# A change to a kernel

A Trainium2 kernel in raw Bass. Each change is traced through the code before it is run; then its result is given, and at the end why.

## The inputs

From the reference program:

~~~python
kernel_name = 'mk_flamingo_gated_d4_seqx_r4_1551c4'
~~~

The reference program's inputs, by name, type and shape:

~~~text
x: float32 [2, 1024, 256]
ctx_1024: float32 [2, 77, 256]
mask_BxS2_bf1: bool [2, 77]
g_xattn: float32 [4]
g_ffn: float32 [4]
L0_xattn_fm_w: float32 [16, 16]
L0_xattn_fm_b: float32 [16]
L0_xattn_fc_w: float32 [256, 512]
L0_xattn_fc_b: float32 [256]
L0_ffn_wg_red: float32 [16, 256]
L0_ffn_wg: float32 [8, 16]
L0_ffn_w1: float32 [8, 256, 1024]
L0_ffn_b1: float32 [8, 1024]
L0_ffn_w2: float32 [8, 1024, 256]
L0_ffn_b2: float32 [8, 256]
L1_xattn_W_lin: float32 [512, 256]
L1_xattn_b_lin: float32 [256]
L1_xattn_W_gate: float32 [512, 256]
L1_xattn_b_gate: float32 [256]
L1_ffn_gate_w: float32 [8, 256]
L1_ffn_w_gate: float32 [8, 256, 352]
L1_ffn_w_up: float32 [8, 256, 352]
L1_ffn_w_down: float32 [8, 352, 256]
L1_ffn_sw_gate: float32 [256, 352]
L1_ffn_sw_up: float32 [256, 352]
L1_ffn_sw_down: float32 [352, 256]
L1_ffn_shared_gate_w: float32 [1, 256]
L2_xattn_WQ: float32 [16, 256, 64]
L2_xattn_WK: float32 [16, 256, 64]
L2_xattn_WV: float32 [16, 256, 64]
L2_xattn_WO: float32 [1024, 256]
L2_ffn_w1: float32 [1024, 256]
L2_ffn_conv_w: float32 [1024, 1, 3]
L2_ffn_conv_b: float32 [1024]
L2_ffn_w2: float32 [256, 1024]
L3_xattn_g_x: float32 [256]
L3_xattn_b_x: float32 [256]
L3_xattn_g_l: float32 [256]
L3_xattn_b_l: float32 [256]
L3_xattn_Wq: float32 [256, 1024]
L3_xattn_Wkv: float32 [256, 2048]
L3_xattn_Wout: float32 [1024, 256]
L3_xattn_g_o: float32 [256]
L3_xattn_b_o: float32 [256]
L3_ffn_cn_w1: float32 [256, 256]
L3_ffn_cn_b1: float32 [256]
L3_ffn_cn_w2: float32 [256, 128]
L3_ffn_cn_b2: float32 [128]
L3_ffn_cn_w3: float32 [128, 64]
L3_ffn_cn_b3: float32 [64]
L3_ffn_cn_w4: float32 [64, 1]
L3_ffn_cn_b4: float32 [1]
L3_ffn_gc_w1: float32 [256, 128]
L3_ffn_gc_b1: float32 [128]
L3_ffn_gc_w2: float32 [128, 64]
L3_ffn_gc_b2: float32 [64]
L3_ffn_gc_w3: float32 [64, 1]
L3_ffn_gc_b3: float32 [1]
L3_ffn_adaptive_range: float32 [1]
~~~

## The kernel

This version passes the check below. Parts that the changes do not touch are left out, as marked.

~~~python
from contextlib import ExitStack
import numpy as np
import concourse.bass as bass
from concourse import mybir
F32 = mybir.dt.float32
BF16 = mybir.dt.bfloat16
U8 = mybir.dt.uint8
U32 = mybir.dt.uint32
ALU = mybir.AluOpType
ACT = mybir.ActivationFunctionType
AX = mybir.AxisListType
P = 128
B, S, D = 2, 1024, 256
T = B * S
NT = T // P
NB = T // 512
KD = D // P
# ... lines 18 to 40 left out
EPS_LN = 1e-5
ALL_STAGES = (0, 1, 2, 3, 4, 5, 6, 7)
def build(nc, A, out, stages=ALL_STAGES):
    ctx = ExitStack()
    with ctx:
        def sb(name, shape, dt=F32):
            return ctx.enter_context(nc.sbuf_tensor(name, shape, dt))
        def sem(name):
            return ctx.enter_context(nc.semaphore(name))
        X = sb("x_res", [P, NT, D])
        XN = sb("xn_tok", [P, NT, D])
        XNT = sb("xn_feat", [P, KD, T])
        CT = sb("ctx_feat", [P, KD, B * C])
        CX = sb("ctx_tok", [C, B, D])
        ident = sb("ident", [P, P])
        identb = sb("identb", [P, P], BF16)
        ones = sb("ones", [P, P])
        gates = sb("gates", [P, 8])
        tg = sb("tg", [P, 8])
        sgn = sb("sgn", [P, 4])
        lnst = sb("lnst", [P, NT, 6])
        lnmv = sb("lnmv", [P, NT, 2])
        lnve = sb("lnve", [P, NT])
        lnsd = sb("lnsd", [P, NT])
        lnrs = sb("lnrs", [P, NT])
        WE = sb("w_even", [P, 9216])
        WO = sb("w_odd", [P, 8192])
        AR = sb("arena", [P, 16384])
        small = sb("small", [P, 640])
# ... lines 70 to 72 left out
        PS = ctx.enter_context(nc.psum_tensor("ps", [P, 8, 512], F32))
        def cut(region, at, *shape, rows=P, dt=F32):
            n = int(np.prod(shape))
            words = n if dt == F32 else n // 2
            v = region[0:rows, at:at + words]
            if dt != F32:
                v = v.bitcast(dt)
            if len(shape) == 2:
                v = v.rearrange("p (a b) -> p a b", a=shape[0])
            if len(shape) == 3:
                v = v.rearrange("p (a b c) -> p a b c", a=shape[0], b=shape[1])
            return v
# ... lines 85 to 180 left out
        s6_z = [cut(AR, 14592 + 512 * i, 2, D) for i in range(2)]
# ... lines 182 to 186 left out
        s6_gb = cut(small, 400, 4, KD)
        s6_cm, s6_nm = cut(small, 420, 2, 2), cut(small, 424, 2, 2)
        s6_sm, s6_rc = cut(small, 428, 2, 4), cut(small, 436, 2, 4)
        psf = PS[:, :, :].rearrange("p a n -> p (a n)")
        s6_sc = [psf[:, 0:KV], psf[:, 5 * 512 - KV:5 * 512]]
        s6_main = [psf[:, 0:S], psf[:, 3 * 512:3 * 512 + S]]
        at2 = PS[:, 2, 0:C]
        s6_both = bass.AP(tensor=at2.tensor, offset=at2.offset, ap=[at2.ap[0], [512 - C, 2], [1, C]])
# ... lines 195 to 211 stand in the diff
        s7_gh1 = cut(small, 520, B)
        s7_gh2 = cut(small, 524, B)
# ... lines 214 to 219 stand in the diff
        const_in = sem("const_in")
        stage_end = sem("stage_end")
        memset_done = sem("memset_done")
# ... lines 223 to 225 left out
        w_in = [sem(f"w{s}_in") for s in range(8)]
        ln_var, ln_std, ln_xn = sem("ln_var"), sem("ln_std"), sem("ln_xn")
        ln_tr, ln_fa, ln_fv = sem("ln_tr"), sem("ln_fa"), sem("ln_fv")
# ... lines 229 to 252 left out
        a6_rb, o6_mm, o6_z, o6_sd = sem("a6_rb"), sem("o6_mm"), sem("o6_z"), sem("o6_sd")
        z6_in, m6_sb, g6_sb, x6_b = sem("z6_in"), sem("m6_sb"), sem("g6_sb"), sem("x6_b")
        q5_n, q5_s, q5_w, q5_b = sem("q5_n"), sem("q5_s"), sem("q5_w"), sem("q5_b")
# ... lines 256 to 261 stand in the diff
        left = {"ps_sel": s1n > 0, "ps_mm": s1n > 0, "pos_sb": s1n > 0, "xs_out": 16 * NT * (s1n > 0), "tx_mm": s1n, "tx_sb": s1n,
                "mu_mm": 8 * s1n, "mu_act": 8 * s1n, "mu_sb": 0, "md_mm": SUB * s1n, "md_sb": SUB * s1n, "yg_in": 16 * NT * (s1n > 0)}
        for nm, v in left.items():
            per[nm, 1] = per[nm, 3] = sem(nm)
            base[nm, 1], base[nm, 3] = 0, int(v)
        for nm, each in (("xs_in", 16), ("ys_out", 16)):
            for i in range(2):
                per[nm, 1, i] = per[nm, 3, i] = sem(f"{nm}{i}")
                base[nm, 1, i], base[nm, 3, i] = 0, each * ((s1n + 1 - i) // 2)
# ... lines 271 to 275 left out
        def meet(eng, s):
            eng.drain().then_inc(stage_end, 1)
            eng.wait_ge(stage_end, 4 * ends[s])
        ln_no = {}
# ... lines 280 to 283 left out
        xn_no, m = {}, 0
# ... lines 285 to 288 left out
        tr_no, n = {}, 0
# ... lines 290 to 294 left out
        up_base = {1: 0, 3: E0 * NB if 1 in stages else 0}
        dn_base = {1: 0, 3: NT if 1 in stages else 0}
        NU = 128
        t6_no, t6_sb, done = {}, {}, {"act": 0, "dve": 0}
        for u in range(NU + 2):
            batch = [(4, u - 2)] if u >= 2 else []
            batch += [(i, u - 1) for i in range(4)] if 1 <= u <= NU else []
            batch += [("r", (u - 2) // 2)] if u % 2 == 0 and u >= 2 else []
            for key in batch:
                eng = "dve" if key[0] in (2, 3) else "act"
# ... lines 305 to 310 stand in the diff
            def ld(dst, src, s):
                sp.dma_start(dst, src).then_inc(s, 16)
            for b in range(4):
                ld(X[:, 4 * b:4 * b + 4, :], A["x"].rearrange("(t p) d -> p t d", p=P)[:, 4 * b:4 * b + 4, :], const_in)
            ld(ident[:, :], A["c_ident"], const_in)
            ld(ones[:, :], A["c_ones"], const_in)
# ... lines 317 to 319 left out
            ld(sgn[:, :], A["c_sgn"], const_in)
            def before(s):
                i = stages.index(s)
                if i >= 2:
                    sp.wait_ge(stage_end, 4 * (i - 1))
            def now(s):
                i = stages.index(s)
                if i >= 1:
                    sp.wait_ge(stage_end, 4 * i)
            def vo_trip(s):
# ... lines 330 to 332 left out
                for u in range(4):
                    b, half = u // 2, u % 2
                    sp.wait_ge(vo_sb, B * H * a + 8 * (u + 1))
                    sp.dma_start(vo_dram[a, b, 8 * half:8 * half + 8].rearrange("h c d -> c h d"),
                                 vt[:, u % 2]).then_inc(vo_out[u], 16)
                for u in range(4):
                    sp.wait_ge(vo_out[u], 16 * (a + 1))
                for b in range(B):
                    flat = vo_dram[a, b].rearrange("h c d -> (h c) d")
                    sp.dma_start(VO[:, b, 0:NF - 1], flat[0:(NF - 1) * P].rearrange("(f p) d -> p f d", p=P)).then_inc(vo_in, 16)
                    sp.dma_start(VO[0:FL, b, NF - 1], flat[(NF - 1) * P:HC]).then_inc(vo_in, 16)
            def expert_tiles(st):
                top = 1 if st == 1 else 2
                n_up = HID0 // P if st == 1 else 3
                def rows(i):
                    if i >= 2:
                        sp.wait_ge(per["tx_mm", st], base["tx_mm", st] + i - 1)
                    ld(mx_x[st][i % 2], xs_dram[st][i * TS:(i + 1) * TS].rearrange("(j p) d -> p j d", p=P), per["xs_in", st, i % 2])
                sp.wait_ge(per["pos_sb", st], base["pos_sb", st] + 1)
                nb = WBUF[st]
                for i in range(SLOTS[st]):
                    q = i % nb
                    if i >= nb:
                        rows(i - nb + 3)
                        up = "mu_act" if st == 1 else "mu_mm"
                        sp.wait_ge(per[up, st], base[up, st] + n_up * (i - nb + 1))
                    elif st == 3 and i == nb - 1:
                        sp.wait_ge(dn_mm, dn_base[3] + NT)
# ... lines 361 to 367 left out
                    if i >= nb:
                        sp.wait_ge(per["md_mm", st], base["md_mm", st] + SUB * (i - nb + 1))
# ... lines 370 to 374 left out
                    if i == 1:
                        sp.wait_ge(per["xs_out", st], base["xs_out", st] + 16 * NT * top)
# ... lines 377 to 382 left out
            for s in stages:
# ... lines 384 to 420 left out
                elif s == 5:
                    ld(s5_w1, A["s5_w1t"].rearrange("(k p) n -> p k n", p=P), w_in[5])
                    ld(s5_w2, A["s5_w2t"].rearrange("(m p) d -> p m d", p=P), w_in[5])
                    ld(s5_cw, A["s5_cw"], w_in[5])
                elif s == 6:
                    ld(s6_gb, A["s6_gb"], w_in[6])
                    ld(s6_mb, A["mask"], w_in[6])
                    ld(s6_gob, A["s6_gob"].partition_broadcast(P), w_in[6])
                    ld(s6_wq, A["s6_wq"].rearrange("(k p) n -> p k n", p=P), w_in[6])
                    ld(s6_wk, A["s6_wk"].rearrange("(k p) n -> p k n", p=P), w_in[6])
                    ld(s6_wv, A["s6_wv"].rearrange("(k p) n -> p k n", p=P), w_in[6])
                    ld(s6_wout, A["s6_wout"].rearrange("(c p) d -> p c d", p=P), w_in[6])
# ... lines 433 to 444 stand in the diff
        def _(pe):
            def mm(o, lhsT, rhs, start=True, stop=True, **kw):
                return pe.matmul(o, lhsT, rhs, start=start, stop=stop, **kw)
            def layer_norm(n, tr):
                for g in range(4):
                    pe.wait_ge(ln_xn, NT * xn_no[n] + 4 * g + 4)
                    for k in range(KD):
                        for j in range(4):
                            last = pe.transpose(PS[:, 2 * g + k, j * P:(j + 1) * P], XN[:, 4 * g + j, k * P:(k + 1) * P], ident[:, :])
                        last.then_inc(ln_tr, 1)
                pe.wait_ge(ln_fa, 4 * (tr + 1))
                pe.wait_ge(ln_fv, 4 * (tr + 1))
            def attention(s, score):
# ... lines 458 to 463 left out
                for t in range(NT + 3):
# ... lines 465 to 479 left out
                    if t >= 3:
# ... lines 481 to 487 left out
                        if s == 4 and u == 4:
                            pe.wait_ge(q5_n, 1)
                            mm(PS[:, 7, D:D + 2], ones[:, :], s5_n[:, 0:2]).then_inc(q5_s, 1)
# ... lines 491 to 494 left out
            def stage0():
# ... lines 496 to 498 left out
                for g in range(NG):
                    for tb in range(NB):
                        if n >= 8:
                            pe.wait_ge(prep_sb, n - 7)
                        mm(PS[:, n % 8, :], s0_bd[:, g % 2], XNT[:, g // 2, tb * 512:(tb + 1) * 512]).then_inc(prep_mm, 1)
# ... lines 504 to 638 left out
            def stage3():
# ... lines 640 to 650 left out
                for i in range(NB + 1):
                    if i < NB:
                        tb = i
# ... lines 654 to 665 left out
                    if i >= 1:
                        tb = i - 1
# ... lines 668 to 707 left out
            def stage5():
                def rows_turn(t):
                    pe.wait_ge(q5_q, t + 1)
                    if t >= 2:
                        pe.wait_ge(q5_t, t - 1)
                    for k in range(KD):
                        last = pe.transpose(PS[:, 6 + t % 2, k * P:(k + 1) * P], XN[:, t, k * P:(k + 1) * P], ident[:, :])
                    last.then_inc(q5_tr, 1)
# ... lines 716 to 732 left out
                for i in range(NT + 3):
                    if i < 8:
                        hidden(8 + i)
                    if i < NT:
# ... lines 737 to 740 left out
                        bank = 0 if i > 8 and i % 2 else 4
# ... lines 742 to 744 left out
                    if 2 <= i < NT + 2:
# ... lines 746 to 749 left out
                        bank = PS[:, 6, :].bitcast(BF16)
# ... lines 751 to 761 left out
            def stage6():
# ... lines 763 to 811 left out
                def p_turn(u, i):
                    pe.wait_ge(a6_p, 2 * u + (1 if i < 2 else 2))
                    bank = bank_free((i, u))
# ... lines 815 to 819 left out
                def ctx_turn(u):
                    bank = bank_free((4, u))
                    pe.transpose(PS[0:C, bank, 0:P], s6_p[u % 2][0][:, S:KV], ident[:, :])
                    pe.transpose(PS[0:C, bank, P:2 * P], s6_p[u % 2][1][:, 0:C], ident[:, :]).then_inc(a6_tr, 1)
                def sums_turn(g):
                    pe.wait_ge(a6_rb, g + 1)
                    bank = bank_free(("r", g))
# ... lines 827 to 854 left out
                for u in range(NU + 5):
# ... lines 856 to 873 left out
                    if 1 <= u <= NU:
                        p_turn(u - 1, 2)
                        p_turn(u - 1, 3)
                    if even:
# ... lines 878 to 880 left out
                        if 2 <= u <= NU:
                            sums_turn((u - 2) // 2)
# ... lines 883 to 935 stand in the diff
                todo[s]()
                meet(pe, s)
        @block.scalar
        def _(act):
            chain = [0]
            def link(ins):
                chain[0] += 1
                ins.then_inc(act_chain, 1)
                act.wait_ge(act_chain, chain[0])
            def layer_norm(n, tr=None, gb=None):
                act.wait_ge(ln_var, n + 1)
                act.activation(lnsd[:, :], lnve[:, :], ACT.Sqrt).then_inc(ln_std, 1)
                if tr is None:
                    return
                for g in range(4):
                    act.wait_ge(ln_tr, 8 * tr + 2 * g + 1)
                    dst = XNT[:, 0, g * 512:(g + 1) * 512]
                    if gb is None:
                        act.activation(dst, PS[:, 2 * g, :], ACT.Copy).then_inc(ln_fa, 1)
                    else:
                        act.activation(dst, PS[:, 2 * g, :], ACT.Identity, bias=gb[:, 3, 0:1], scale=gb[:, 2, 0:1]).then_inc(ln_fa, 1)
            def attention(s, scale):
# ... lines 958 to 962 left out
                for t in range(NT + 2):
                    if t < NT:
                        act.wait_ge(at_sub, t0 + t + 1)
                        act.activation(pr[:, t % 3], pr[:, t % 3], ACT.Exp, scale=scale).then_inc(at_exp, 1)
                    if t >= 2:
# ... lines 968 to 971 left out
                        act.activation(pt[:, u % 2, 0:8 * P], PS[:, 4:6, :].rearrange("p a n -> p (a n)"), ACT.Copy).then_inc(at_pta, 1)
            def stage0():
# ... lines 974 to 976 left out
                for g in range(NG):
                    for tb in range(NB):
                        act.wait_ge(prep_mm, n + 1)
                        act.activation(s0_qf[:, g, tb * 512:(tb + 1) * 512], PS[:, n % 8, :], ACT.Exp, bias=s0_zb).then_inc(prep_sb, 1)
                        n += 1
                for g in range(NG):
                    act.wait_ge(prep_mm, n + 1)
                    act.activation(s0_kf[:, g, :], PS[:, n % 8, 0:B * C], ACT.Exp, bias=s0_zb).then_inc(prep_sb, 1)
                    n += 1
                attention(0, 1.0 / 16.0)
            def stage4():
                layer_norm(ln_no[4], tr_no[4])
                pb = 20 if 0 in stages else 0
                for n in range(16):
                    act.wait_ge(prep_mm, pb + n + 1)
                    act.activation((s4_kt, s4_vt)[n % 2][:, n // 2], PS[:, n % 8, 0:B * C], ACT.Copy).then_inc(prep_sb, 1)
                for u in range(B * H):
                    h, kc = divmod(u, KD)
                    act.wait_ge(prep_mm, pb + 16 + u + 1)
                    act.activation(s4_mk[:, :, kc, h * C:(h + 1) * C], PS[:, u % 4, 0:B * C].rearrange("p (b c) -> p b c", b=B), ACT.Copy).then_inc(prep_sb, 1)
                attention(4, DH ** -0.5)
            def stage1():
                layer_norm(ln_no[1], tr_no[1])
                act.wait_ge(gv_ss, 1)
                act.activation(s1_wgn[:, 1:2], s1_wgn[:, 0:1], ACT.Sqrt).then_inc(gv_n, 1)
                act.wait_ge(gt_mm, 4)
                act.activation(s1_xrt.rearrange("p (a n) -> p a n", a=4), PS[0:16, 0:4, :], ACT.Copy).then_inc(gt_sb, 1)
# ... lines 1004 to 1006 left out
                act.activation(s1_rwt.rearrange("p (a n) -> p a n", a=4), PS[0:E0, 0:4, :], ACT.Copy).then_inc(gt_sb, 1)
# ... lines 1008 to 1053 left out
            def stage5():
# ... lines 1055 to 1058 left out
                def rows_copy(t):
                    act.wait_ge(q5_tr, t + 1)
                    act.activation(XNT[:, :, t * P:(t + 1) * P], PS[:, 6 + t % 2, 0:D].rearrange("p (k n) -> p k n", k=KD), ACT.Copy).then_inc(q5_t, 1)
# ... lines 1062 to 1076 left out
                for i in range(NT + 3):
# ... lines 1078 to 1085 left out
                    if i < NT:
                        act.wait_ge(t5_c, i + 1)
                        bank = 0 if i > 8 and i % 2 else 4
                        ps = PS[:, bank:bank + 2, :].rearrange("p a n -> p (a n)")
                        act.activation(s5_q2f[i % 2], ps, ACT.Identity, bias=s5_mg, scale=s5_c2[:, i:i + 1]).then_inc(t5_f, 1)
                    if 1 <= i <= NT:
# ... lines 1092 to 1095 left out
                        act.activation(s5_q2[u % 2], s5_q2f[u % 2], ACT.Copy, bias=-MAGIC).then_inc(t5_q2, 1)
                    if i < 8:
                        silu(8 + i)
            def stage6():
                act.wait_ge(w_in[6], 16 * 7)
# ... lines 1101 to 1103 left out
                act.wait_ge(ln_var, n0 + 3)
                act.activation(lnsd[0:C, 0:B], lnve[0:C, 0:B], ACT.Sqrt).then_inc(ln_std, 1)
# ... lines 1106 to 1109 left out
                def piece(n, j):
                    act.wait_ge(c6_mm, 8 * n + j + 1)
                    bank = j if n == 0 else 7
# ... lines 1113 to 1130 left out
                for u in range(NU + 5):
                    even = u % 2 == 0
                    n, j = u // 8 + 1, u % 8
                    if 2 <= u < NU + 2:
                        v = u - 2
                        g, c0 = v // 2, (v % 2) * P
                        bank = turned((4, v))
# ... lines 1138 to 1140 left out
                    if 1 <= u <= NU:
                        v = u - 1
                        g, c0 = v // 2, (v % 2) * P
                        for i in range(2):
                            bank = turned((i, v))
                            if g >= 2:
                                act.wait_ge(a6_o, g - 1)
                            act.activation(s6_pt[g % 2][0][:, 4 * i:4 * i + 4, c0:c0 + P], PS[:, bank, :].rearrange("p (a n) -> p a n", a=4), ACT.Copy).then_inc(a6_pta, 1)
# ... lines 1149 to 1154 left out
                    if even:
                        if n < 16:
                            piece(n, j + 1)
                        if 2 <= u <= NU:
                            g = (u - 2) // 2
                            bank = turned(("r", g))
                            act.activation(s6_r[g % 2], PS[:, bank, 0:2 * P], ACT.Copy).then_inc(a6_pta, 1)
                        if u >= 4 and (u // 2 - 2) % 32 >= 28:
                            g = u // 2 - 2
                            t = 8 * (g // 32) + 2 * (g % 4)
# ... lines 1165 to 1199 stand in the diff
            for s in stages:
                todo[s]()
                meet(act, s)
        @block.gpsimd
        def _(pool):
            if 0 in stages:
                pool.memset(s0_kfb, 0.0).then_inc(memset_done, 1)
            pool.memset(zero[:, :], 0.0).then_inc(memset_done, 1)
            pool.wait_ge(memset_done, 2 if 0 in stages else 1)
# ... lines 1209 to 1212 left out
            def expert_tiles(st):
                top = 1 if st == 1 else 2
                pool.wait_ge(per["pos_sb", st], base["pos_sb", st] + 1)
# ... lines 1216 to 1220 left out
                for i in range(SLOTS[st]):
                    pool.wait_ge(per["md_sb", st], base["md_sb", st] + SUB * (i + 1))
                    pool.dma_start(ys_dram[st][i * TS:(i + 1) * TS].rearrange("(j p) d -> p j d", p=P), mx_y[st][i % 2]).then_inc(per["ys_out", st, i % 2], 16)
                pool.wait_ge(per["ys_out", st, 0], base["ys_out", st, 0] + 16 * ((SLOTS[st] + 1) // 2))
                pool.wait_ge(per["ys_out", st, 1], base["ys_out", st, 1] + 16 * (SLOTS[st] // 2))
# ... lines 1226 to 1230 left out
            for s in stages:
                if s in (1, 3):
                    expert_tiles(s)
                if s == 6:
# ... lines 1235 to 1237 left out
                    pool.wait_ge(ln_xn, NT * (xn_no[ln_no[6]] + 1))
                    pool.tensor_tensor(X[:, :, :], X[:, :, :], s6_gob[:, 1].unsqueeze(1).broadcast_to([P, NT, D]), ALU.add).then_inc(x6_b, 1)
                meet(pool, s)
        @block.vector
        def _(dve):
            chain = [0]
            def link(ins):
                chain[0] += 1
                ins.then_inc(dve_chain, 1)
                dve.wait_ge(dve_chain, chain[0])
            def layer_norm(n, tr=None, src=X, gb=None):
                for t in range(NT):
                    last = dve.bn_stats(lnst[:, t, :], src[:, t, :])
                link(last)
                for t in range(NT):
                    last = dve.bn_aggr(lnmv[:, t, :], lnst[:, t, :])
                link(last)
                dve.tensor_scalar(lnve[:, :], lnmv[:, :, 1], EPS_LN, None, ALU.add).then_inc(ln_var, 1)
                dve.wait_ge(ln_std, n + 1)
                link(dve.reciprocal(lnrs[:, :], lnsd[:, :]))
                for t in range(NT):
                    dve.tensor_scalar(XN[:, t, :], src[:, t, :], lnmv[:, t, 0:1], lnrs[:, t:t + 1], ALU.subtract, ALU.mult).then_inc(ln_xn, 1)
                if tr is None:
                    dve.wait_ge(ln_xn, NT * (xn_no[n] + 1))
                    return
                for g in range(4):
                    dve.wait_ge(ln_tr, 8 * tr + 2 * g + 2)
                    dst = XNT[:, 1, g * 512:(g + 1) * 512]
                    if gb is None:
                        dve.tensor_copy(dst, PS[:, 2 * g + 1, :]).then_inc(ln_fv, 1)
                    else:
                        dve.tensor_scalar(dst, PS[:, 2 * g + 1, :], gb[:, 2, 1:2], gb[:, 3, 1:2], ALU.mult, ALU.add).then_inc(ln_fv, 1)
# ... lines 1270 to 1551 left out
            def stage5():
# ... lines 1553 to 1588 left out
                for i in range(NT + 4):
# ... lines 1590 to 1594 left out
                    if i < NT:
                        bank = 0 if i > 8 and i % 2 else 4
# ... lines 1597 to 1600 left out
                        dve.reciprocal(s5_c2[:, i:i + 1], s5_m2[:, i:i + 1]).then_inc(t5_c, 1)
# ... lines 1602 to 1608 left out
            def stage6():
                dve.wait_ge(w_in[6], 16 * 7)
# ... lines 1611 to 1619 left out
                dve.tensor_scalar(lnve[0:C, 0:B], lnmv[0:C, 0:B, 1], EPS_LN, None, ALU.add).then_inc(ln_var, 1)
                link(dve.tensor_copy(s6_mbf, s6_mb))
                link(dve.tensor_scalar(s6_mbf, s6_mbf, -1.0, -NEG, ALU.add, ALU.mult))
                dve.wait_ge(ln_std, n0 + 3)
# ... lines 1624 to 1631 left out
                dve.tensor_scalar(s6_gob, s6_gob, tg[:, 3:4], None, ALU.mult).then_inc(g6_sb, 1)
                def piece(n, j):
                    dve.wait_ge(c6_mm, 8 * n + j + 1)
                    bank = j if n == 0 else 7
# ... lines 1636 to 1644 left out
                def normed(g):
# ... lines 1646 to 1653 left out
                    dve.tensor_scalar(lnve[:, t:t + 2], lnmv[:, t:t + 2, 1], EPS_LN, None, ALU.add)
                    for i in range(2):
                        last = dve.scalar_tensor_tensor(out=s6_z[g % 2][:, i], in0=PS[:, 7, i * D:(i + 1) * D], scalar=lnmv[:, t + i, 0:1],
                                                        in1=s6_gob[:, 0], op0=ALU.subtract, op1=ALU.mult)
                    last.then_inc(o6_z, 1)
                def added(g):
                    t = 8 * (g // 32) + 2 * (g % 4)
                    no = 4 * (g // 32) + g % 32 - 27
                    dve.wait_ge(x6_b, 1)
# ... lines 1663 to 1670 stand in the diff
                    even = u % 2 == 0
                    n, j = u // 8 + 1, u % 8
                    if even and 2 <= u <= NU:
                        g = (u - 2) // 2
                        dve.wait_ge(a6_p, 4 * g + 4)
                        link(dve.reciprocal(s6_rc[:, g % 2], s6_sm[:, g % 2]))
# ... lines 1677 to 1704 left out
                            dve.tensor_copy(s6_pt[g % 2][1][:, 4 * (i - 2):4 * (i - 2) + 4, c0:c0 + P], PS[:, 5 + t % 2, :].rearrange("p (a n) -> p a n", a=4)).then_inc(a6_ptv, 1)
                    if even and u >= 4 and (u // 2 - 2) % 32 >= 28:
                        normed(u // 2 - 2)
# ... lines 1708 to 1741 stand in the diff
            dve.tensor_copy(identb[:, :], ident[:, :])
            dve.tensor_copy(onesb[:, :], ones[:, :])
            for s in stages:
                todo[s]()
                meet(dve, s)
def layouts(i):
    f = {k: np.asarray(v) for k, v in i.items()}
    a = {}
    a["x"] = f["x"].reshape(T, D)
# ... lines 1751 to 1828 left out
~~~

## The check

Each version is built for the chip and then run in the instruction-level simulator with its race detector on. The run must end, and the outputs must be finite and agree with the reference within bounds. A version can fail by a data race, a semaphore race, a deadlock, NaN or inf, wrong values, a read of memory that it has not written, or a refusal by the build. The simulator fills memory that was never written with NaN and refuses most reads of bytes that still belong to an earlier tile.

## Change 1, to the kernel above

~~~diff
--- before.py
+++ after.py
@@ -195,17 +195,18 @@
         s7_w1 = cut(WO, 0, KD, D)
         s7_w2 = cut(WO, 512, KD, P)
         s7_w3 = cut(WO, 768, 64)
-        s7_w4 = cut(WO, 832, 1, rows=64)
-        s7_w4b = cut(WO, 840, P, rows=64)
+        s7_w4 = cut(WO, 832, 1)
+        s7_w4b = cut(WO, 840, P)
         s7_g1 = cut(WO, 1000, KD, P)
         s7_g2 = cut(WO, 1256, 64)
         s7_g3 = cut(WO, 1320, 1, rows=64)
         s7_g3b = cut(WO, 1328, P, rows=64)
         s7_b = cut(WO, 1500, 9)
+        s7_b3 = cut(WO, 1512, 9)
         s7_o = XNT
         s7_h1 = cut(AR, 0, KD, T)
         s7_h2 = cut(AR, 4096, T)
-        s7_h3 = cut(AR, 6144, T, rows=64)
+        s7_h3 = cut(AR, 6144, 2, 512)
         s7_c = cut(AR, 8192, T)
         s7_u = cut(AR, 10240, KD, 512)
         s7_mean = cut(small, 512, KD, B)
@@ -214,6 +215,7 @@
         s7_gf = cut(small, 528, B)
         s7_cb = cut(small, 532, B)
         s7_ar6 = cut(small, 536, 3)
+        s7_nb = cut(small, 320, NT)
         xs_dram = {st: nc.dram_tensor(f"expert_rows_in{st}", [SLOTS[st] * TS, D], F32).ap() for st in (1, 3)}
         ys_dram = {st: nc.dram_tensor(f"expert_rows_out{st}", [SLOTS[st] * TS, D], F32).ap() for st in (1, 3)}
         vo_dram = nc.dram_tensor("vo_rows", [2, B, H, C, D], F32).ap()
@@ -256,6 +258,7 @@
         cn6_x, cn6_tr, cn6_f, a6_pta, a6_ptv = sem("cn6_x"), sem("cn6_tr"), sem("cn6_f"), sem("a6_pta"), sem("a6_ptv")
         m7, gc7_mm, gc7, f7_tr, f7_add = sem("m7"), sem("gc7_mm"), sem("gc7"), sem("f7_tr"), sem("f7_add")
         n7_mm, n7_act, n7_dve = sem("n7_mm"), sem("n7_act"), sem("n7_dve")
+        xb7, nb7 = sem("xb7"), sem("nb7")
         out_done = sem("out_done")
         per, base = {}, {}
         s1n = SLOTS[1] if 1 in stages else 0
@@ -305,6 +308,16 @@
                 done[eng] += 1
                 t6_no[key] = len(t6_no)
                 t6_sb[t6_no[key]] = (eng, done[eng])
+        STEPS = 6
+        def n7(layer, s, i=0):
+            at = 4 + 9 * s
+            if layer == 1:
+                return i if s == 0 else at - 9 + (2, 4, 7, 8)[i]
+            if layer == 2:
+                return at + i
+            if layer == 3:
+                return at + (3 if s < STEPS - 1 else 2)
+            return at + (5 if s < STEPS - 1 else 3) + i
         block = ctx.enter_context(nc.Block())
         @block.sync
         def _(sp):
@@ -433,12 +446,13 @@
                 elif s == 7:
                     for dst, src in ((s7_w1, A["s7_w1"].rearrange("(k p) n -> p k n", p=P)),
                                      (s7_w2, A["s7_w2"].rearrange("(k p) n -> p k n", p=P)),
-                                     (s7_w3, A["s7_w3"]), (s7_w4, A["s7_w4"]),
+                                     (s7_w3, A["s7_w3"]), (s7_w4[0:64], A["s7_w4"]), (s7_w4[64:P], A["s7_w4"]),
+                                     (s7_b3[0:64], A["s7_b"][0:64]), (s7_b3[64:P], A["s7_b"][0:64]),
                                      (s7_g1, A["s7_g1"].rearrange("(k p) n -> p k n", p=P)),
                                      (s7_g2, A["s7_g2"]), (s7_g3, A["s7_g3"]), (s7_b, A["s7_b"])):
                         ld(dst, src, w_in[7])
-            sp.wait_ge(stage_end, 4 * len(stages))
             for b in range(4):
+                sp.wait_ge(f7_add, 2 * b + 2)
                 sp.dma_start(out.rearrange("(t p) d -> p t d", p=P)[:, 4 * b:4 * b + 4, :], X[:, 4 * b:4 * b + 4, :]).then_inc(out_done, 16)
             sp.wait_ge(out_done, 64)
         @block.tensor
@@ -883,53 +897,102 @@
                         if u >= 4 and (u // 2 - 2) % 32 >= 28:
                             project(u // 2 - 2)
             def stage7():
-                layer_norm(ln_no[7], tr_no[7])
-                pe.wait_ge(w_in[7], 16 * 8)
-                pe.wait_ge(m7, 1)
-                for k in range(KD):
-                    last = mm(PS[:, 0, 0:B], s7_g1[:, k], s7_mean[:, k], start=(k == 0), stop=(k == 1))
-                last.then_inc(gc7_mm, 1)
-                pe.wait_ge(gc7, 1)
-                mm(PS[0:64, 1, 0:B], s7_g2, s7_gh1).then_inc(gc7_mm, 1)
-                pe.wait_ge(gc7, 2)
-                mm(PS[:, 2, 0:B], s7_g3b, s7_gh2[0:64]).then_inc(gc7_mm, 1)
-                pe.wait_ge(gc7, 3)
-                n = 0
-                for cyc in range(3):
-                    base = 20 * cyc
-                    for i in range(20):
-                        if n >= 8:
-                            pe.wait_ge(n7_act, n - 7)
-                        o = PS[:, n % 8, :]
-                        if i < 8:
-                            tb, m = divmod(i, 2)
-                            if cyc:
-                                pe.wait_ge(n7_dve, NB * (cyc - 1) + tb + 1)
-                            for k in range(KD):
-                                last = mm(o, s7_w1[:, k, m * P:(m + 1) * P], s7_o[:, k, tb * 512:(tb + 1) * 512], start=(k == 0), stop=(k == 1))
-                        elif i < 12:
-                            tb = i - 8
-                            pe.wait_ge(n7_act, base + 2 * tb + 2)
-                            for k in range(KD):
-                                last = mm(o, s7_w2[:, k], s7_h1[:, k, tb * 512:(tb + 1) * 512], start=(k == 0), stop=(k == 1))
-                        elif i < 16:
-                            tb = i - 12
-                            pe.wait_ge(n7_act, base + 8 + tb + 1)
-                            last = mm(o[0:64], s7_w3, s7_h2[:, tb * 512:(tb + 1) * 512])
-                        else:
-                            tb = i - 16
-                            pe.wait_ge(n7_act, base + 12 + tb + 1)
-                            last = mm(o, s7_w4b, s7_h3[:, tb * 512:(tb + 1) * 512])
-                        last.then_inc(n7_mm, 1)
-                        n += 1
-                pe.wait_ge(n7_act, n)
-                for t in range(NT):
-                    pe.wait_ge(n7_dve, NB * 2 + t // 4 + 1)
-                    if t >= 8:
-                        pe.wait_ge(f7_add, t - 7)
+                tr = tr_no[7]
+                def rows_turn(g):
+                    if g < 2:
+                        pe.wait_ge(ln_xn, NT * xn_no[ln_no[7]] + 4 * g + 4)
+                    else:
+                        pe.wait_ge(xb7, 4 * g - 4)
                     for k in range(KD):
-                        last = pe.transpose(PS[:, t % 8, k * P:(k + 1) * P], s7_o[:, k, t * P:(t + 1) * P], ident[:, :])
+                        for j in range(4):
+                            last = pe.transpose(PS[:, 2 * g + k, j * P:(j + 1) * P], XN[:, 4 * g + j, k * P:(k + 1) * P], ident[:, :])
+                        last.then_inc(ln_tr, 1)
+                def bank(n):
+                    if n >= 6:
+                        pe.wait_ge(n7_act, n - 5)
+                    else:
+                        pe.wait_ge(ln_fa, 4 * tr + n // 2 + 1)
+                        pe.wait_ge(ln_fv, 4 * tr + n // 2 + 1)
+                    return n % 6
+                def layer1(s, i):
+                    tb, m = 2 * (s % 2) + i // 2, i % 2
+                    o = PS[:, bank(n7(1, s, i)), :]
+                    if s < 2:
+                        pe.wait_ge(ln_fa, 4 * tr + tb + 1)
+                        pe.wait_ge(ln_fv, 4 * tr + tb + 1)
+                    else:
+                        pe.wait_ge(n7_dve, 2 * (s - 2) + i // 2 + 1)
+                    for k in range(KD):
+                        last = mm(o, s7_w1[:, k, m * P:(m + 1) * P], s7_o[:, k, tb * 512:(tb + 1) * 512], start=(k == 0), stop=(k == 1))
+                    last.then_inc(n7_mm, 1)
+                def layer2(s, j):
+                    tb = 2 * (s % 2) + j
+                    o = PS[:, bank(n7(2, s, j)), :]
+                    pe.wait_ge(n7_act, n7(1, s, 2 * j + 1) + 1)
+                    for k in range(KD):
+                        last = mm(o, s7_w2[:, k], s7_h1[:, k, tb * 512:(tb + 1) * 512], start=(k == 0), stop=(k == 1))
+                    last.then_inc(n7_mm, 1)
+                def layer3(s):
+                    q = bank(n7(3, s))
+                    pe.wait_ge(n7_act, n7(2, s, 1) + 1)
+                    for j in range(2):
+                        tb = 2 * (s % 2) + j
+                        last = mm(PS[64 * j:64 * j + 64, q, :], s7_w3, s7_h2[:, tb * 512:(tb + 1) * 512])
+                    last.then_inc(n7_mm, 1)
+                def layer4(s):
+                    q = [bank(n7(4, s, j)) for j in range(2)]
+                    pe.wait_ge(n7_act, n7(3, s) + 1)
+                    for j in range(2):
+                        mm(PS[:, q[j], :], s7_w4b[64 * j:64 * j + 64], s7_h3[64 * j:64 * j + 64, s % 2]).then_inc(n7_mm, 1)
+                def back(p):
+                    pe.wait_ge(n7_dve, 8 + p // 2 + 1)
+                    if p >= 2:
+                        pe.wait_ge(f7_add, p - 1)
+                    for i in range(2):
+                        for k in range(KD):
+                            last = pe.transpose(PS[:, 6 + p % 2, i * D + k * P:i * D + (k + 1) * P], s7_o[:, k, (2 * p + i) * P:(2 * p + i + 1) * P], ident[:, :])
                     last.then_inc(f7_tr, 1)
+                for g in range(3):
+                    rows_turn(g)
+                pe.wait_ge(w_in[7], 16 * 11)
+                layer1(0, 0)
+                layer1(0, 1)
+                rows_turn(3)
+                layer1(0, 2)
+                layer1(0, 3)
+                for s in range(STEPS):
+                    more = s + 1 < STEPS
+                    layer2(s, 0)
+                    layer2(s, 1)
+                    if s == 0:
+                        pe.wait_ge(m7, 1)
+                        for k in range(KD):
+                            last = mm(PS[:, 7, 0:B], s7_g1[:, k], s7_mean[:, k], start=(k == 0), stop=(k == 1))
+                        last.then_inc(gc7_mm, 1)
+                    if more:
+                        layer1(s + 1, 0)
+                    else:
+                        back(0)
+                        back(1)
+                    layer3(s)
+                    if s == 0:
+                        pe.wait_ge(gc7, 1)
+                        mm(PS[0:64, 7, 8:8 + B], s7_g2, s7_gh1).then_inc(gc7_mm, 1)
+                    if more:
+                        layer1(s + 1, 1)
+                    else:
+                        back(2)
+                    if s == 0:
+                        pe.wait_ge(gc7, 2)
+                        mm(PS[:, 7, 16:16 + B], s7_g3b, s7_gh2[0:64]).then_inc(gc7_mm, 1)
+                    layer4(s)
+                    if more:
+                        layer1(s + 1, 2)
+                        layer1(s + 1, 3)
+                    else:
+                        back(3)
+                for p in range(4, 8):
+                    back(p)
             todo = {0: stage0, 1: stage1, 2: stage2, 3: stage3, 4: stage4, 5: stage5, 6: stage6, 7: stage7}
             pe.wait_ge(const_in, 16 * 10)
             for s in stages:
@@ -1165,35 +1228,65 @@
                             act.wait_ge(o6_z, 4 * (g // 32) + g % 32 - 27)
                             act.activation(lnsd[:, t:t + 2], lnve[:, t:t + 2], ACT.Sqrt).then_inc(o6_sd, 1)
             def stage7():
-                layer_norm(ln_no[7], tr_no[7])
-                act.wait_ge(w_in[7], 16 * 8)
-                act.wait_ge(gc7_mm, 1)
-                act.activation(s7_gh1, PS[:, 0, 0:B], ACT.Gelu, bias=s7_b[:, 4:5]).then_inc(gc7, 1)
-                act.wait_ge(gc7_mm, 2)
-                act.activation(s7_gh2[0:64], PS[0:64, 1, 0:B], ACT.Gelu, bias=s7_b[0:64, 5:6]).then_inc(gc7, 1)
-                act.wait_ge(gc7_mm, 3)
-                act.activation(s7_gf, PS[:, 2, 0:B], ACT.Sigmoid, bias=s7_b[:, 7:8]).then_inc(gc7, 1)
-                n = 0
-                for cyc in range(3):
-                    for i in range(20):
-                        act.wait_ge(n7_mm, n + 1)
-                        o = PS[:, n % 8, :]
-                        if i < 8:
-                            tb, m = divmod(i, 2)
-                            last = act.activation(s7_h1[:, m, tb * 512:(tb + 1) * 512], o, ACT.Gelu, bias=s7_b[:, m:m + 1])
-                        elif i < 12:
-                            tb = i - 8
-                            last = act.activation(s7_h2[:, tb * 512:(tb + 1) * 512], o, ACT.Gelu, bias=s7_b[:, 2:3])
-                        elif i < 16:
-                            tb = i - 12
-                            last = act.activation(s7_h3[:, tb * 512:(tb + 1) * 512], o[0:64], ACT.Gelu, bias=s7_b[0:64, 3:4])
-                        else:
-                            tb = i - 16
-                            if cyc:
-                                act.wait_ge(n7_dve, NB * (cyc - 1) + tb + 1)
-                            last = act.activation(s7_c[:, tb * 512:(tb + 1) * 512], o, ACT.Sigmoid, bias=s7_b[:, 6:7])
-                        last.then_inc(n7_act, 1)
-                        n += 1
+                n = ln_no[7]
+                act.wait_ge(ln_var, n + 1)
+                act.activation(lnsd[:, :], lnve[:, :], ACT.Sqrt).then_inc(ln_std, 1)
+                act.wait_ge(nb7, 1)
+                def rows_norm(t):
+                    act.activation(XN[:, t, :], X[:, t, :], ACT.Identity, bias=s7_nb[:, t:t + 1], scale=lnrs[:, t:t + 1]).then_inc(xb7, 1)
+                def rows_copy(g):
+                    act.wait_ge(ln_tr, 8 * tr_no[7] + 2 * g + 1)
+                    act.activation(XNT[:, 0, g * 512:(g + 1) * 512], PS[:, 2 * g, :], ACT.Copy).then_inc(ln_fa, 1)
+                for t in range(8, 12):
+                    rows_norm(t)
+                rows_copy(0)
+                for t in range(12, 14):
+                    rows_norm(t)
+                rows_copy(1)
+                for t in range(14, 16):
+                    rows_norm(t)
+                act.wait_ge(w_in[7], 16 * 11)
+                def layer1(s, i):
+                    tb, m = 2 * (s % 2) + i // 2, i % 2
+                    j = n7(1, s, i)
+                    act.wait_ge(n7_mm, j + 1)
+                    act.activation(s7_h1[:, m, tb * 512:(tb + 1) * 512], PS[:, j % 6, :], ACT.Gelu, bias=s7_b[:, m:m + 1]).then_inc(n7_act, 1)
+                rows_copy(2)
+                layer1(0, 0)
+                layer1(0, 1)
+                rows_copy(3)
+                layer1(0, 2)
+                layer1(0, 3)
+                for s in range(STEPS):
+                    more = s + 1 < STEPS
+                    for j in range(2):
+                        tb = 2 * (s % 2) + j
+                        act.wait_ge(n7_mm, n7(2, s, j) + 1)
+                        act.activation(s7_h2[:, tb * 512:(tb + 1) * 512], PS[:, n7(2, s, j) % 6, :], ACT.Gelu, bias=s7_b[:, 2:3]).then_inc(n7_act, 1)
+                    if s == 0:
+                        act.wait_ge(gc7_mm, 1)
+                        act.activation(s7_gh1, PS[:, 7, 0:B], ACT.Gelu, bias=s7_b[:, 4:5]).then_inc(gc7, 1)
+                    if more:
+                        layer1(s + 1, 0)
+                    act.wait_ge(n7_mm, n7(3, s) + 1)
+                    act.activation(s7_h3[:, s % 2], PS[:, n7(3, s) % 6, :], ACT.Gelu, bias=s7_b3[:, 3:4]).then_inc(n7_act, 1)
+                    if s == 0:
+                        act.wait_ge(gc7_mm, 2)
+                        act.activation(s7_gh2[0:64], PS[0:64, 7, 8:8 + B], ACT.Gelu, bias=s7_b[0:64, 5:6]).then_inc(gc7, 1)
+                    if more:
+                        layer1(s + 1, 1)
+                    if s == 0:
+                        act.wait_ge(gc7_mm, 3)
+                        act.activation(s7_gf, PS[:, 7, 16:16 + B], ACT.Sigmoid, bias=s7_b[:, 7:8]).then_inc(gc7, 1)
+                    for j in range(2):
+                        tb = 2 * (s % 2) + j
+                        act.wait_ge(n7_mm, n7(4, s, j) + 1)
+                        if s >= 2:
+                            act.wait_ge(n7_dve, 2 * (s - 2) + j + 1)
+                        act.activation(s7_c[:, tb * 512:(tb + 1) * 512], PS[:, n7(4, s, j) % 6, :], ACT.Sigmoid, bias=s7_b[:, 6:7]).then_inc(n7_act, 1)
+                    if more:
+                        layer1(s + 1, 2)
+                        layer1(s + 1, 3)
             todo = {0: stage0, 1: stage1, 2: stage2, 3: stage3, 4: stage4, 5: stage5, 6: stage6, 7: stage7}
             act.wait_ge(const_in, 16 * 10)
             act.activation(tg[:, :], gates[:, :], ACT.Tanh).then_inc(tanh_done, 1)
@@ -1663,8 +1756,13 @@
                     dve.wait_ge(o6_sd, no)
                     link(dve.reciprocal(lnrs[:, t:t + 2], lnsd[:, t:t + 2]))
                     for i in range(2):
-                        dve.scalar_tensor_tensor(out=X[:, t + i, :], in0=s6_z[g % 2][:, i], scalar=lnrs[:, t + i:t + i + 1], in1=X[:, t + i, :],
-                                                 op0=ALU.mult, op1=ALU.add)
+                        last = dve.scalar_tensor_tensor(out=X[:, t + i, :], in0=s6_z[g % 2][:, i], scalar=lnrs[:, t + i:t + i + 1], in1=X[:, t + i, :],
+                                                        op0=ALU.mult, op1=ALU.add)
+                    link(last)
+                    for i in range(2):
+                        last = dve.bn_stats(lnst[:, t + i, :], X[:, t + i, :])
+                    if g == NU // 2 - 1:
+                        link(last)
                 for j in range(0, 8, 2):
                     piece(0, j)
                 for u in range(NU + 6):
@@ -1708,34 +1806,54 @@
                     if not even and u >= 5 and ((u - 1) // 2 - 2) % 32 >= 28:
                         added((u - 1) // 2 - 2)
             def stage7():
-                layer_norm(ln_no[7], tr_no[7])
-                dve.wait_ge(ln_fa, 4 * (tr_no[7] + 1))
-                dve.wait_ge(ln_fv, 4 * (tr_no[7] + 1))
-                dve.wait_ge(w_in[7], 16 * 8)
+                n, tr = ln_no[7], tr_no[7]
+                for t in range(NT):
+                    last = dve.bn_aggr(lnmv[:, t, :], lnst[:, t, :])
+                link(last)
+                dve.tensor_scalar(lnve[:, :], lnmv[:, :, 1], EPS_LN, None, ALU.add).then_inc(ln_var, 1)
+                dve.wait_ge(ln_std, n + 1)
+                link(dve.reciprocal(lnrs[:, :], lnsd[:, :]))
+                dve.scalar_tensor_tensor(out=s7_nb, in0=lnmv[:, :, 0], scalar=-1.0, in1=lnrs[:, :], op0=ALU.mult, op1=ALU.mult).then_inc(nb7, 1)
+                for t in range(8):
+                    dve.tensor_scalar(XN[:, t, :], X[:, t, :], lnmv[:, t, 0:1], lnrs[:, t:t + 1], ALU.subtract, ALU.mult).then_inc(ln_xn, 1)
+                for g in range(4):
+                    dve.wait_ge(ln_tr, 8 * tr + 2 * g + 2)
+                    dve.tensor_copy(XNT[:, 1, g * 512:(g + 1) * 512], PS[:, 2 * g + 1, :]).then_inc(ln_fv, 1)
+                dve.wait_ge(ln_fa, 4 * (tr + 1))
+                dve.wait_ge(ln_fv, 4 * (tr + 1))
+                dve.wait_ge(w_in[7], 16 * 11)
                 link(dve.tensor_reduce(s7_mean, XNT[:, :, :].rearrange("p k (b n) -> p k b n", b=B), AX.X, ALU.add))
                 dve.tensor_scalar(s7_g3b, ones[0:64, :], s7_g3, None, ALU.mult)
-                dve.tensor_scalar(s7_w4b, ones[0:64, :], s7_w4, None, ALU.mult)
+                dve.tensor_scalar(s7_w4b, ones[:, :], s7_w4, None, ALU.mult)
                 dve.tensor_scalar(s7_mean, s7_mean, 1.0 / S, None, ALU.mult).then_inc(m7, 1)
                 dve.tensor_scalar(s7_ar6[:, 0:1], s7_b[:, 8:9], 0.6, None, ALU.mult)
                 dve.tensor_scalar(s7_ar6[:, 1:2], s7_b[:, 8:9], 1.4, None, ALU.mult)
                 link(dve.tensor_scalar(s7_ar6[:, 2:3], s7_b[:, 8:9], -1.0, 0.1, ALU.mult, ALU.add))
                 dve.wait_ge(gc7, 3)
                 link(dve.tensor_scalar(s7_cb, s7_gf, s7_ar6[:, 1:2], s7_ar6[:, 2:3], ALU.mult, ALU.add))
-                for cyc in range(3):
-                    for tb in range(NB):
-                        dve.wait_ge(n7_act, 20 * cyc + 16 + tb + 1)
-                        if cyc == 0:
-                            pass
-                        cc = s7_c[:, tb * 512:(tb + 1) * 512]
-                        o = s7_o[:, :, tb * 512:(tb + 1) * 512]
-                        link(dve.tensor_scalar(cc, cc, s7_ar6[:, 0:1], s7_cb[:, tb // 2:tb // 2 + 1], ALU.mult, ALU.add))
-                        dve.tensor_tensor(s7_u[:, 0], cc, o[:, 1], ALU.mult)
-                        link(dve.tensor_tensor(s7_u[:, 1], cc, o[:, 0], ALU.mult))
-                        dve.scalar_tensor_tensor(out=o[:, 0], in0=s7_u[:, 0], scalar=sgn[:, 1:2], in1=o[:, 0], op0=ALU.mult, op1=ALU.add)
-                        dve.scalar_tensor_tensor(out=o[:, 1], in0=s7_u[:, 1], scalar=sgn[:, 2:3], in1=o[:, 1], op0=ALU.mult, op1=ALU.add).then_inc(n7_dve, 1)
-                for t in range(NT):
-                    dve.wait_ge(f7_tr, t + 1)
-                    dve.scalar_tensor_tensor(out=X[:, t, :], in0=PS[:, t % 8, 0:D], scalar=tg[:, 7:8], in1=X[:, t, :], op0=ALU.mult, op1=ALU.add).then_inc(f7_add, 1)
+                def twist(s, j):
+                    tb = 2 * (s % 2) + j
+                    dve.wait_ge(n7_act, n7(4, s, j) + 1)
+                    cc = s7_c[:, tb * 512:(tb + 1) * 512]
+                    o = s7_o[:, :, tb * 512:(tb + 1) * 512]
+                    link(dve.tensor_scalar(cc, cc, s7_ar6[:, 0:1], s7_cb[:, tb // 2:tb // 2 + 1], ALU.mult, ALU.add))
+                    dve.tensor_tensor(s7_u[:, 0], cc, o[:, 1], ALU.mult)
+                    link(dve.tensor_tensor(s7_u[:, 1], cc, o[:, 0], ALU.mult))
+                    dve.scalar_tensor_tensor(out=o[:, 0], in0=s7_u[:, 0], scalar=sgn[:, 1:2], in1=o[:, 0], op0=ALU.mult, op1=ALU.add)
+                    dve.scalar_tensor_tensor(out=o[:, 1], in0=s7_u[:, 1], scalar=sgn[:, 2:3], in1=o[:, 1], op0=ALU.mult, op1=ALU.add).then_inc(n7_dve, 1)
+                def added(p):
+                    dve.wait_ge(f7_tr, p + 1)
+                    x = X[:, 2 * p:2 * p + 2, :].rearrange("p a b -> p (a b)")
+                    dve.scalar_tensor_tensor(out=x, in0=PS[:, 6 + p % 2, :], scalar=tg[:, 7:8], in1=x, op0=ALU.mult, op1=ALU.add).then_inc(f7_add, 1)
+                for s in range(STEPS - 1):
+                    twist(s, 0)
+                    twist(s, 1)
+                for p in range(4):
+                    added(p)
+                twist(STEPS - 1, 0)
+                twist(STEPS - 1, 1)
+                for p in range(4, 8):
+                    added(p)
             todo = {0: stage0, 1: stage1, 2: stage2, 3: stage3, 4: stage4, 5: stage5, 6: stage6, 7: stage7}
             dve.wait_ge(const_in, 16 * 10)
             dve.wait_ge(tanh_done, 1)
~~~

### Trace

1. Hunks, in order.
   - Layout: `s7_w4` and `s7_w4b` grow to 128 rows. `s7_b3` is new at WO 1512..1520, `s7_h3` becomes [P,2,512] at AR 6144..7167, and `s7_nb` is new at small 320..335.
   - New semaphores `xb7` and `nb7`, and a numbering function `n7` with `STEPS = 6`.
   - SP: 11 loads for stage 7. Output DMAs wait on `f7_add` instead of `stage_end`.
   - PE stage 7: jobs on banks 0-5, with gates and the way back on banks 6 and 7.
   - ACT stage 7: normalises rows 8-15, then follows the same job order.
   - DVE stage 6 `added`: `bn_stats` moves here. DVE stage 7: half the rows, `twist`, and paired `added`.

2. Space and loads. AR holds h1 0..4095, h2 4096..6143, h3 6144..7167, c 8192..10239 and u 10240..11263, so nothing overlaps. In WO, w4b ends at 967 and g1 starts at 1000; b ends at 1508 and b3 starts at 1512. The loads are w1, w2, w3, w4 twice, b3 twice, g1, g2, g3 and b: 11, matching `16 * 11` on PE, ACT and DVE. Both halves of `s7_w4` and `s7_b3` are filled. Small 320..335 is clear of stage 7's 512..538; the other owners are partly left out.

3. Does `n7` match both queues? PE in s=0: layer1 is 0..3, layer2 is 4,5, layer1(1,0) is 13-9+2=6, layer3 is 7, layer1(1,1) is 8, layer4 is 9,10, and layer1(1,2..3) is 11,12. Step 1 starts at 13. At s=5, at=49: layer2 49,50, layer3 51, layer4 52,53. ACT issues the same sequence, so `n7_act` and `n7_mm` each count jobs in number order.

4. Bank reuse. For n>=6 PE waits `n7_act >= n-5`, which is job n-6, the last user of bank n%6. For n<6 it waits on both row copies of group n//2, which owned banks 2g and 2g+1. Job 4 waits for group 2. `rows_turn(3)` uses banks 6 and 7, while jobs 0 and 1 use 0 and 1. This closes.

5. Start-up cycle? `rows_turn(2)` needs `xb7 >= 4`, given by ACT rows 8..11 before any copy. `rows_turn(3)` needs 8, and ACT finishes rows 12..15 after copies 0 and 1, which need only turns 0 and 1. ACT's `rows_copy(2)` precedes job 0, and PE issued turn 2 before job 0. `rows_copy(3)` follows jobs 0 and 1 on both queues. DVE reaches `m7` after all four groups, all issued before PE's `wait_ge(m7, 1)`. No cycle.

6. Row normalisation. DVE links `lnrs`, then writes `s7_nb` = -mean*rstd with `nb7`; ACT waits `nb7` before reading both. PE waits `ln_xn` at base+4 and base+8 for rows 0..7. Only 8 increments now arrive instead of 16, but no later norm uses the count.

7. Statistics from stage 6. `added` runs for g=28..31 and 60..63, so t=0,2,4,6,8,10,12,14 with i=0,1: all 16 rows. The link before `bn_stats` covers the X write, and g=63 equals `NU // 2 - 1`, so the last write is linked. This matters because the Trainium skill's VectorE page says its pipeline flush does not make a same-engine read-after-write safe. `x6_b` is waited earlier, so X is final. Could a later `normed` overwrite rows already done? It handles a different t for each g, but its `bn_stats` lines are left out; the printed `lnmv[:, t:t + 2]` is indexed by t.

8. Gates in bank 7. The first matmul waits `m7`, which follows DVE's copy out of bank 7. The second waits `gc7 >= 1`, the third `gc7 >= 2`, and each ACT read precedes the next write. Columns 0, 8 and 16 are separate. ACT's order is layer2, gate 1, job 6, job 7, gate 2, job 8, gate 3, jobs 9 and 10, consistent with PE.

9. Layer 3 as two halves. Outputs go to partitions 0-63 and 64-127 of one bank, both with start. The Trainium skill's PSUM page limits the clear to the quadrants written, so the second does not disturb the first. ACT reads after the increment on the last matmul; MATMULs complete in program order. `s7_b3[:, 3:4]` gives each half the same bias.

10. Layer 4: operands start at partition 0 or 64 on both sides, K=64. These are different row tiles, a hazard only if they share a bank; the numbers are consecutive (9 and 10 give banks 3 and 4; 52 and 53 give 4 and 5), so the banks differ. `s7_w4b` is written before the DVE instruction that posts `m7`, which PE has waited for.

11. Buffer reuse. h1 of step s+2 is written after ACT waited for layer2(s); h2 after layer3(s); h3[s%2] after layer4(s). For s>=2, c waits `n7_dve >= 2(s-2)+j+1`, which is twist(s-2,j). Layer1 at s>=2 reads `s7_o` after that same twist. At s=2, i=0 the value is 1; at s=5, i=3 it is 8. Twist(s) writes only after its layer 4, which follows layer 1's reads.

12. Tail. back(0) and back(1) wait 9, the count after twist(4,0), for tiles 0..3. back(2) and back(3) wait 10; back(4) waits 11 and back(7) waits 12. For p>=2, `f7_add >= p-1` frees the bank used by p-2. Could DVE's `added(3)` before twist(5) block? It needs back(3), which follows layer4(5) on PE. Layer4(5) needs only ACT's job 51, and ACT needs `n7_dve` 7 and 8 at its jobs 52 and 53. All precede twist(5), so no cycle.

13. Output. Block b waits `f7_add >= 2b+2`: pairs 2b and 2b+1, rows 4b..4b+3, exactly the DMA's rows. The last wait is 8, equal to the total. Each pair fills 512 columns in the order i*D+k*P, matching the flattened X rows.

14. Weighing. Banks, counts and reuse all close. The riskiest new access is the reuse of `lnst` from stage 6, closed by the link before `bn_stats` and the one at g=63, with `normed`'s hidden rows a residual doubt; small 320..335 is another. The forecast is a pass.

Verdict before the run: it passes the check (chance of passing: 88 in 100).

### Result

The version passed the check. It also gave the right result on a Trainium2 chip.

## Why change 1 passed

A near version failed with a data race:

~~~text
PsumBankConflict: PSUM bank conflict (core 0): PE WRITE(ps) and the earlier DVE READ(ps) both use PSUM bank 5, partitions 0-31, and nothing orders them: the earlier instruction is DVE instruction #2816 and engine PE is only synchronized with DVE instructions through #2815.
Prior Instruction I-22982 : DVE TensorCopy wait:S[ln_tr]>=54 out=[dt.float32@xn_feat_set+3072:[[4096, 128], [1, 512]]] in=[dt.float32@ps_set+2560:[[4096, 128], [1, 512]]]  update:S[ln_fv]++1
[cut]
~~~

From that version to this one:

~~~diff
--- before.py
+++ after.py
@@ -911,4 +911,7 @@
                     if n >= 6:
                         pe.wait_ge(n7_act, n - 5)
+                    else:
+                        pe.wait_ge(ln_fa, 4 * tr + n // 2 + 1)
+                        pe.wait_ge(ln_fv, 4 * tr + n // 2 + 1)
                     return n % 6
                 def layer1(s, i):
~~~

The tightest place is job 5, `layer2(0, 1)`, the first write of PE to bank 5 in the new scheme. Before it, `rows_turn(2)` filled bank 5 and DVE copies it out with `dve.tensor_copy(XNT[:, 1, g * 512:(g + 1) * 512], PS[:, 2 * g + 1, :])`.

The message names that copy. Offset 2560 is 5 x 512, bank 5; destination 3072 is 2048 + 1024, so g=2; the wait of 54 is 8 x 6 + 6, so tr is 6.

Without the `else` branch, PE has waited for `ln_fv` only up to the second group, through `layer1`'s tb=1, and for ACT's jobs 0 to 3. ACT never waits for DVE's third copy, so nothing orders it. The message leaves the PE instruction unnamed; job 5 is the likely one. Jobs 1 and 3 are covered by `layer1`'s own waits, and bank 4 by ACT's `rows_copy(2)` before job 0.

The line `pe.wait_ge(ln_fv, 4 * tr + n // 2 + 1)` asks for 4 x 6 + 3 = 27 at n=5, which the named copy supplies. The deciding rule, that a bank's reader must be ordered before another engine's write, is in the message and in the Trainium skill's PSUM page.

The trace in hindsight. Step 4 decided it: for n<6 PE waits on both copies of group n//2, so job 5 waits for group 2. Step 14 nevertheless ranked `lnst` as the riskiest access, not bank 5.

Step 12 is false in "Layer4(5) needs only ACT's job 51": `back(2)` stands before it in PE's queue and waits for `n7_dve` 10 and `f7_add` 1. DVE supplies both, from twist(4,1) and added(0), before `added(3)`, so there is still no cycle.

Steps 2 and 7 rested partly on left-out owners of `small` and left-out lines of `normed`. The pass, in simulator and on chip, shows no harm from either in these runs.

To carry over. When PSUM banks filled by a transpose are handed to a new rotation of matmuls, check for each first reuse that PE is ordered after the exact engine that reads that bank, directly or through an engine that waited for it; a wait on ACT's progress does not cover a copy by DVE that ACT has not waited for.
